# A change to a kernel

A Trainium2 kernel in Tile. Each change is traced through the code before it is run; then its result is given, and at the end why.

## The inputs

From the reference program:

~~~python
kernel_name = 'mk_gnn_ffn_d2_gnn_r16_6a7632'
~~~

The reference program's inputs, by name, type and shape:

~~~text
x: float32 [3125, 256]
src: int32 [50000]
dst: int32 [50000]
L0_gnn_W: float32 [256, 512]
L0_gnn_b: float32 [256]
L0_ffn_Wg: float32 [8, 256]
L0_ffn_bg: float32 [8]
L0_ffn_W1: float32 [8, 1024, 256]
L0_ffn_b1: float32 [8, 1024]
L0_ffn_W2: float32 [8, 256, 1024]
L0_ffn_b2: float32 [8, 256]
L1_gnn_W1: float32 [256, 256]
L1_gnn_W2: float32 [256, 256]
L1_gnn_b: float32 [256]
L1_ffn_router_w: float32 [8, 256]
L1_ffn_w1: float32 [8, 256, 256]
L1_ffn_b1: float32 [8, 256]
L1_ffn_w2: float32 [8, 256, 256]
L1_ffn_b2: float32 [8, 256]
~~~

## The kernel

This version passes the check below. Parts that the changes do not touch are left out, as marked.

~~~python
from contextlib import ExitStack
import concourse.bass as bass
import concourse.tile as tile
from concourse import mybir
from concourse.masks import make_identity
from concourse._compat import with_exitstack
F32 = mybir.dt.float32
F16 = mybir.dt.float16
BF16 = mybir.dt.bfloat16
I32 = mybir.dt.int32
AF = mybir.ActivationFunctionType
OP = mybir.AluOpType
AX = mybir.AxisListType
P = 128
D = 256
N = 3125
# ... lines 17 to 23 stand in the diff
NG = (CD + GE - 1) // GE
GC = 20
NK = (E + T * (P - 1)) // P
KC = 416
NE = 8
H = 1024
HC = H // P
KD = D // P
EPS = 1e-5
assert NK <= KC
S = 256
SH = S // P
# ... lines 36 to 41 stand in the diff
    return bass.AP(tensor=ap.tensor, offset=ap.offset, ap=[[0, P], [1, n]])
@with_exitstack
def gnn_ffn_kernel(ctx: ExitStack, tc: tile.TileContext, x, src_a, src_d, dst_d, dst_row,
                   gW, gb, fWg, fbg, fW1, fb1, fW2, fb2,
                   hW1, hW2, hb, rW, mw1, mb1, mw2, mb2, out):
    nc = tc.nc
    PSUM = bass.MemoryType.PSUM
    const = ctx.enter_context(tc.tile_pool(name="const", bufs=1))
    keep = ctx.enter_context(tc.tile_pool(name="keep", bufs=1))
    small = ctx.enter_context(tc.tile_pool(name="small", bufs=2))
    rows = ctx.enter_context(tc.tile_pool(name="rows", bufs=2))
    psum = ctx.enter_context(tc.tile_pool(name="psum", bufs=2, space=PSUM))
    dram = ctx.enter_context(tc.tile_pool(name="dram", bufs=1, space=bass.MemoryType.DRAM))
    def bank(shape, dtype, tag, bufs=2):
        return psum.tile(shape, dtype, tag=tag, name=tag, bufs=bufs)
    X = keep.tile([P, T, D], F32)
    nc.vector.memset(X[:, T - 1, :], 0.0)
    si_all = keep.tile([P, CD], I32)
    nc.sync.dma_start(out=si_all, in_=src_d)
    di_all = keep.tile([P, CD], I32)
# ... lines 62 to 65 left out
    ident = const.tile([P, P], F32)
# ... lines 67 to 70 left out
    nc.gpsimd.iota(iota_i, pattern=[[1, KC]], base=0, channel_multiplier=0)
    iota_f = const.tile([P, KC], F32)
    nc.vector.tensor_copy(iota_f, iota_i)
    iota_h = const.tile([P, KC], F16)
    nc.vector.tensor_copy(iota_h, iota_i)
    iota_b = const.tile([P, P], BF16)
    nc.vector.tensor_copy(iota_b, iota_i[:, :P])
    before = const.tile([P, NE, NE], F32)
    nc.gpsimd.memset(before, 1.0)
    nc.gpsimd.affine_select(out=before, in_=before, compare_op=OP.is_gt, fill=0.0, base=0,
                            pattern=[[1, NE], [-1, NE]], channel_multiplier=0)
    upper = const.tile([P, P], F32)
    nc.gpsimd.memset(upper, 1.0)
    nc.gpsimd.affine_select(out=upper, in_=upper, compare_op=OP.is_gt, fill=0.0, base=0,
                            pattern=[[1, P]], channel_multiplier=-1)
    upper_b = const.tile([P, P], BF16)
    nc.vector.tensor_copy(upper_b, upper)
    ones_f = const.tile([P, P], F32)
    nc.vector.memset(ones_f, 1.0)
    ones_b = const.tile([P, 1], BF16)
# ... lines 91 to 96 stand in the diff
    nc.vector.tensor_copy(row2, rowi)
    real = const.tile([P, 1], F32)
    nc.vector.tensor_scalar(real, row2[:, 0:1], float(2 * LAST), None, OP.is_lt)
    gWt = const.tile([P, 2 * KD, D], F32)
    nc.scalar.dma_start(out=gWt, in_=gW.rearrange("(k p) o -> p k o", p=P))
    gbt = const.tile([P, D], F32)
    nc.scalar.dma_start(out=gbt, in_=broadcast_rows(gb, D))
    fWgt = const.tile([P, KD, NE], F32)
    nc.scalar.dma_start(out=fWgt, in_=fWg.rearrange("(k p) e -> p k e", p=P))
    fbgt = const.tile([P, NE], F32)
# ... lines 107 to 109 left out
    hW1t = const.tile([P, KD, D], F32)
    nc.scalar.dma_start(out=hW1t, in_=hW1.rearrange("(k p) o -> p k o", p=P))
    hW2t = const.tile([P, KD, D], F32)
    nc.scalar.dma_start(out=hW2t, in_=hW2.rearrange("(k p) o -> p k o", p=P))
    hbt = const.tile([P, D], F32)
    nc.scalar.dma_start(out=hbt, in_=broadcast_rows(hb, D))
    rWt = const.tile([P, KD, NE], F32)
    nc.scalar.dma_start(out=rWt, in_=rW.rearrange("(k p) e -> p k e", p=P))
    mb2t = const.tile([NE, D], F32)
    nc.scalar.dma_start(out=mb2t, in_=mb2)
    deg = keep.tile([P, T], F32)
# ... lines 121 to 123 left out
    with tc.tile_pool(name="edges", bufs=2) as ep:
# ... lines 125 to 136 left out
        spread = ep.tile([P, P, GP], BF16, bufs=1)
        nc.vector.tensor_copy(spread, iota_i[:, :P, None].to_broadcast([P, P, GP]))
        wexp = ep.tile([P, GP], I32, bufs=1)
        nc.gpsimd.iota(wexp, pattern=[[8, GP]], base=3, channel_multiplier=0)
# ... lines 141 to 144 left out
        sums = ep.tile([P, NG, 2, T], F32, bufs=1)
# ... lines 146 to 160 left out
        nc.gpsimd.iota(lanei, pattern=[[0, 1]], base=0, channel_multiplier=1 << 12)
# ... lines 162 to 183 left out
        nc.vector.tensor_reduce(last, key.rearrange("p g t -> p t g"), AX.X, OP.max)
        nc.vector.tensor_scalar(has, last, 0.5, None, OP.is_gt)
        lasti = ep.tile([P, T], I32, bufs=1)
        nc.vector.tensor_copy(lasti, last)
        group = ep.tile([P, T], I32, bufs=1)
        nc.vector.tensor_scalar(group, lasti, 8, None, OP.logical_shift_right)
        nc.vector.tensor_scalar(lasti, lasti, 255, None, OP.bitwise_and)
        nc.vector.tensor_scalar(lasti, lasti, -3.0, 0.0, OP.add, OP.max)
        nc.vector.tensor_scalar(lasti, lasti, 3, None, OP.logical_shift_right)
        chunk = keep.tile([P, T], I32)
# ... lines 194 to 202 stand in the diff
            nc.vector.bn_aggr(mv[:, i, :], st)
        nc.scalar.activation(mv[:, :n, 1], mv[:, :n, 1], AF.Sqrt, bias=eps)
        nc.vector.reciprocal(mv[:, :n, 1], mv[:, :n, 1])
        return mv
    def normed(dst, src, mv, i):
        nc.vector.tensor_scalar(dst, src, mv[:, i, 0:1], mv[:, i, 1:2], OP.subtract, OP.mult)
    node = const.tile([P, T], F32)
    nodei = const.tile([P, T], I32)
    nc.gpsimd.iota(nodei, pattern=[[P, T]], base=0, channel_multiplier=1)
    nc.vector.tensor_copy(node, nodei)
    with tc.tile_pool(name="gnn", bufs=3) as gp:
        for t0, t1 in groups(T, 5):
            ts_ = list(range(t0, t1))
            pick = gp.tile([P, 5, P], F32)
            for t in ts_:
                er = gp.tile([P, 2, P], F32, bufs=6)
                nc.gpsimd.indirect_dma_start(
                    out=er.rearrange("p i l -> p (i l)"), out_offset=None, in_=etab.rearrange("c i l -> c (i l)"),
                    in_offset=bass.IndirectOffsetOnAxis(ap=chunk[:, t:t + 1], axis=0))
# ... lines 222 to 235 left out
            for t in ts_:
# ... lines 237 to 242 left out
                hT = rows.tile([P, 2 * KD, P], F32, name="hT4")
                nc.scalar.copy(hT, pt)
                po = bank([P, D], F32, "y")
# ... lines 246 to 249 left out
    def top2(score, score_exp, comb, best, sel):
        with tc.tile_pool(name="top2", bufs=1) as tp:
            shape = [P, T, NE, NE]
            mine = score[:, :, :, None].to_broadcast(shape)
# ... lines 254 to 261 left out
            nc.vector.tensor_reduce(rank, beat, AX.X, OP.add)
            nc.vector.scalar_tensor_tensor(comb, rank, 1.5, score_exp, OP.is_lt, OP.mult)
            nc.vector.tensor_scalar(best, rank, 0.5, None, OP.is_lt)
            nc.vector.tensor_scalar(sel, rank, 1.5, None, OP.is_lt)
            total = tp.tile([P, T], F32)
            nc.vector.tensor_reduce(total, comb, AX.X, OP.add)
            nc.vector.tensor_scalar(total, total, 1e-12, None, OP.max)
            nc.vector.reciprocal(total, total)
# ... lines 270 to 276 stand in the diff
        else:
            nc.vector.tensor_tensor(score, pl, bias[:, None, :].to_broadcast([P, T, NE]), OP.add)
        high = small.tile([P, T], F32, name="high")
        nc.vector.tensor_reduce(high, score, AX.X, OP.max)
        ex = keep.tile([P, T, NE], F32, tag="ex", name="ex")
        nc.vector.tensor_tensor(ex, score, high[:, :, None].to_broadcast([P, T, NE]), OP.subtract)
        nc.scalar.activation(ex, ex, AF.Exp)
        r = Routed()
        r.comb = keep.tile([P, T, NE], F32, tag="comb", name="comb")
        best = keep.tile([P, T, NE], F32, tag="best", name="best")
# ... lines 287 to 295 left out
        with tc.tile_pool(name="route", bufs=1) as rp:
# ... lines 297 to 324 left out
            place = rp.tile([P, NE, T], F32)
            nc.vector.tensor_sub(place.rearrange("p e t -> p (e t)"), flat, count)
            nc.vector.tensor_add(place, place, pp[:, 0])
            nc.vector.tensor_add(place, place, shift[:, :, None].to_broadcast([P, NE, T]))
            past = rp.tile([1, NS, NE], F32)
            nc.vector.tensor_tensor(past, iota_f[0:1, :NS, None].to_broadcast([1, NS, NE]),
                                    last[0:1, None, :].to_broadcast([1, NS, NE]), OP.is_ge)
            who = rp.tile([1, NS], F32)
            nc.vector.tensor_reduce(who, past, AX.X, OP.add)
            r.expert = small.tile([1, NS], I32, name="expert")
            nc.vector.tensor_scalar(r.expert, who, float(NE - 1), None, OP.min)
# ... lines 336 to 342 stand in the diff
                nc.vector.tensor_reduce(at[:, i, :], got, AX.X, OP.add)
                got = rp.tile([P, T, NE], F32, name="got")
                nc.vector.tensor_mul(got, one[i], r.comb)
                nc.vector.tensor_reduce(r.weight[:, i, :], got, AX.X, OP.add)
            away = rp.tile([P, 1], F32)
            nc.vector.tensor_scalar(away, real, -float(NL * P), float(NL * P), OP.mult, OP.add)
            nc.vector.tensor_scalar(at[:, :, T - 1], at[:, :, T - 1], away, None, OP.add)
            ati = rp.tile([P, 2, T], I32)
            nc.vector.tensor_copy(ati, at)
            qi = rp.tile([P, 2, T], I32)
# ... lines 353 to 358 left out
            pt = bank([P, 2, NL], F32, "tr")
# ... lines 360 to 386 left out
    def add_bias(comb, b2t, t):
        pc = bank([NE, P], F32, "tr")
        nc.tensor.transpose(pc, comb[:, t, :], ident)
        combT = small.tile([NE, P], F32, name="combT")
        nc.scalar.copy(combT, pc)
        pb = bank([P, D], F32, "y")
        nc.tensor.matmul(pb, combT, b2t, start=True, stop=True)
        nc.vector.tensor_add(X[:, t, :], X[:, t, :], pb)
    def norm_and_score(Wt, xtab, also=None):
        pl = bank([P, T, NE], F32, "big")
        for t0, t1 in groups(T, 5):
            mv = norm_stats(lambda t: X[:, t, :], list(range(t0, t1)), "x")
            xn = rows.tile([P, 5, D], F32, name="xn5")
            for t in range(t0, t1):
                normed(xn[:, t - t0, :], X[:, t, :], mv, t - t0)
                pt = bank([P, KD, P], F32, "tr")
                for k in range(KD):
                    nc.tensor.transpose(pt[:, k, :], xn[:, t - t0, k * P:(k + 1) * P], ident)
                hT = rows.tile([P, KD, P], F32, name="hT2")
                nc.scalar.copy(hT, pt)
                for k in range(KD):
                    nc.tensor.matmul(pl[:, t, :], hT[:, k, :], Wt[:, k, :], start=(k == 0), stop=(k == KD - 1))
                if also:
                    also(t, xn[:, t - t0, :])
            nc.sync.dma_start(out=xtab[t0 * P:t1 * P, :].rearrange("(t p) d -> p t d", p=P),
                              in_=xn[:, :t1 - t0, :])
        return pl
    def experts(fp, r, xtab, ytab, W1, b1, W2, nh, act, steps):
        for s0, s1 in groups(NS, 16):
# ... lines 416 to 418 left out
            for s in range(s0, s1):
                e = bass.ds(who[s - s0], 1)
                w1 = fp.tile([P, KD, nh * P], F32, name="w1")
                nc.sync.dma_start(out=w1, in_=W1[e].rearrange("e (k p) h -> p (e k) h", p=P))
                w2 = fp.tile([P, nh, D], F32, name="w2")
# ... lines 424 to 427 left out
                for j in range(SH):
                    c = s * SH + j
                    g = fp.tile([P, D], F32, name="g", bufs=6)
                    nc.gpsimd.indirect_dma_start(
                        out=g, out_offset=None, in_=xtab,
                        in_offset=bass.IndirectOffsetOnAxis(ap=r.take[:, c:c + 1], axis=0))
# ... lines 434 to 438 left out
                for c0, c1 in groups(nh, 2):
                    ph = bank([P, 2, S], F32, "big")
                    for c in range(c0, c1):
# ... lines 442 to 444 left out
                        nc.scalar.activation(h[:, c, :], ph[:, c - c0, :], act, bias=bt[:, 0, c:c + 1])
                for j in range(SH):
                    py = bank([P, D], F32, "y")
                    for c in range(nh):
                        nc.tensor.matmul(py, h[:, c, j * P:(j + 1) * P], w2[:, c, :],
                                         start=(c == 0), stop=(c == nh - 1))
                    ys = fp.tile([P, D], F32, name="ys", bufs=4)
                    nc.vector.tensor_copy(ys, py)
                    c = s * SH + j
                    nc.gpsimd.indirect_dma_start(
# ... lines 455 to 466 stand in the diff
            for t in range(t0, t1):
                n = P if t < T - 1 else LAST
                for i in range(2):
                    nc.vector.scalar_tensor_tensor(X[:n, t, :], y2[:n, t - t0, i, :], r.weight[:n, i, t:t + 1],
                                                   X[:n, t, :], OP.mult, OP.add)
            if done:
# ... lines 473 to 682 stand in the diff
        c = -(-a.size // n)
        return np.pad(a, (0, n * c - a.size), constant_values=-1).reshape(c, n).T
    return {
        "x": i["x"],
        "src_a": lanes(i["src"], LA),
        "src_d": lanes(i["src"], P),
        "dst_d": lanes(i["dst"], P),
        "dst_row": i["dst"].reshape(E, 1),
# ... lines 691 to 722 left out
~~~

## The check

Each version is built for the chip and then run in the instruction-level simulator with its race detector on. The run must end, and the outputs must be finite and agree with the reference within bounds. A version can fail by a data race, a semaphore race, a deadlock, NaN or inf, wrong values, a read of memory that it has not written, or a refusal by the build. The simulator fills memory that was never written with NaN and refuses most reads of bytes that still belong to an earlier tile. Tile gives a tile its slot at its first write; tiles of one tag take their slots in the order in which the code first writes them, while other ready work may be reordered; a deadlock over slots is found when the kernel is built.

## Change 1, to the kernel above

~~~diff
--- before.py
+++ after.py
@@ -17,7 +17,7 @@
 T = (N + P - 1) // P
 LAST = N - (T - 1) * P
 E = 50000
-LA = P
+LA = 1
 CD = (E + P - 1) // P
 GE = 31
 GP = GE + 1
@@ -36,6 +36,12 @@
 NS = (2 * N + NE * (S - 1)) // S
 NL = 64
 assert NS * SH <= NL
+W = 4
+GT = P // W
+GW = (T * GT + P - 1) // P
+B = 32
+NB = (E - P) // B + 2
+BL = (E + B - 1) // B
 def groups(n, size):
     return [(a, min(a + size, n)) for a in range(0, n, size)]
 def broadcast_rows(ap, n):
@@ -91,6 +97,8 @@
     nc.vector.memset(ones_b, 1.0)
     all_b = const.tile([P, P], BF16)
     nc.vector.memset(all_b, 1.0)
+    zero_b = const.tile([P, 2 * D], BF16)
+    nc.vector.memset(zero_b, 0.0)
     rowi = const.tile([P, 2], I32)
     nc.gpsimd.iota(rowi, pattern=[[1, 2]], base=0, channel_multiplier=2)
     row2 = const.tile([P, 2], F32)
@@ -194,9 +202,10 @@
         nc.vector.scalar_tensor_tensor(chunk, group, float(GE), lasti, OP.mult, OP.add)
         nc.scalar.activation(deg, deg, AF.Sqrt)
         nc.vector.reciprocal(deg, deg)
-    def norm_stats(get, tiles_, tag):
+    def norm_stats(get, tiles_, tag, mv=None):
         n = len(tiles_)
-        mv = small.tile([P, T, 2], F32, tag="mv" + tag, name="mv" + tag)
+        if mv is None:
+            mv = small.tile([P, T, 2], F32, tag="mv" + tag, name="mv" + tag)
         for i, t in enumerate(tiles_):
             st = small.tile([P, 6], F32, tag="st", name="st", bufs=4)
             nc.vector.bn_stats(st, get(t))
@@ -270,7 +279,7 @@
             nc.vector.tensor_mul(comb, comb, total[:, :, None].to_broadcast([P, T, NE]))
     class Routed:
         pass
-    def route(pl, bias, softmax_first):
+    def route(pl, bias, softmax_first, layer):
         score = keep.tile([P, T, NE], F32, tag="score", name="score")
         if bias is None:
             nc.vector.tensor_copy(score, pl)
@@ -336,7 +345,7 @@
             one = [best, rp.tile([P, T, NE], F32, name="second")]
             nc.vector.tensor_sub(one[1], sel, best)
             at = rp.tile([P, 2, T], F32)
-            r.weight = keep.tile([P, 2, T], F32, tag="weight", name="weight")
+            r.weight = keep.tile([P, 2, T], F32, tag=f"weight{layer}", name="weight")
             for i in range(2):
                 got = rp.tile([P, T, NE], F32, name="got")
                 nc.vector.tensor_mul(got, one[i], place.rearrange("p e t -> p t e"))
@@ -455,12 +464,13 @@
                         out=ytab, out_offset=bass.IndirectOffsetOnAxis(ap=r.put[:, c:c + 1], axis=0),
                         in_=ys, in_offset=None, bounds_check=2 * N - 1, oob_is_err=False)
                 steps()
-    def combined(fp, r, ytab, done=None):
-        for t0, t1 in groups(T, 5):
-            y2 = fp.tile([P, 5, 2, D], F32, name="y2")
+    def combined(fp, r, ytab, done=None, size=5):
+        for t0, t1 in groups(T, size):
+            y2 = fp.tile([P, size, 2, D], F32, name="y2")
             whole = min(t1, T - 1)
-            nc.sync.dma_start(out=y2[:, :whole - t0],
-                              in_=ytab[2 * t0 * P:2 * whole * P, :].rearrange("(t p i) d -> p t i d", p=P, i=2))
+            if whole > t0:
+                nc.sync.dma_start(out=y2[:, :whole - t0],
+                                  in_=ytab[2 * t0 * P:2 * whole * P, :].rearrange("(t p i) d -> p t i d", p=P, i=2))
             if t1 == T:
                 nc.sync.dma_start(out=y2[:LAST, T - 1 - t0],
                                   in_=ytab[2 * (T - 1) * P:2 * N, :].rearrange("(p i) d -> p i d", i=2))
@@ -473,210 +483,376 @@
                 done(t0, t1)
     xtab = dram.tile([T * P, D], F32, name="xtab")
     ytab = dram.tile([2 * N, D], F32, name="ytab")
-    routed = route(norm_and_score(fWgt, xtab), fbgt, False)
+    routed = route(norm_and_score(fWgt, xtab), fbgt, False, 1)
     for t in range(T):
         add_bias(routed.comb, fb2t, t)
-    idx = keep.tile([P, KC], I32)
-    local = keep.tile([P, KC], F32)
-    dtile = keep.tile([1, KC], I32)
-    with tc.tile_pool(name="ffn", bufs=2) as fp, tc.tile_pool(name="sort", bufs=1) as sp:
-        def work(tag, dtype, n=CD):
-            return sp.tile([P, KC], dtype, tag=tag, name=tag)[:, :n]
-        def sort_steps():
-            di = di_all
-            si = si_all
-            ti = work("i2", I32)
-            nc.vector.tensor_scalar(ti, di, 7, None, OP.arith_shift_right)
-            tb = sp.tile([P, CD], BF16)
-            nc.vector.tensor_copy(tb, ti)
-            hot = sp.tile([P, CD, T], BF16)
-            pcnt = bank([T, CD], F32, "sa", 1)
-            for a, b in groups(CD, 4 * GC):
-                n = b - a
-                nc.vector.tensor_tensor(hot[:, a:b], tb[:, a:b, None].to_broadcast([P, n, T]),
-                                        iota_b[:, None, :T].to_broadcast([P, n, T]), OP.is_equal)
-                for c in range(a, b):
-                    nc.tensor.matmul(pcnt[:, c:c + 1], hot[:, c, :], ones_b, start=True, stop=True)
+    wtab = dram.tile([NB, 2, P], I32, name="wtab")
+    atab = dram.tile([T, P, T * P], BF16, name="atab")
+    itab = dram.tile([GW * P, W], F32, name="itab")
+    missed = keep.tile([1, 1], I32)
+    some_in = keep.tile([P, T], F32)
+    def count_steps(sp):
+        for i, a in enumerate((src_a, dst_row)):
+            nc.sync.dma_start(out=wtab[:NB - 1, i, :],
+                              in_=bass.AP(tensor=a.tensor, offset=a.offset, ap=[[B, NB - 1], [1, P]]))
+            nc.sync.dma_start(out=wtab[NB - 1:, i, :],
+                              in_=bass.AP(tensor=a.tensor, offset=a.offset + E - P, ap=[[P, 1], [1, P]]))
+        qs = sp.tile([P, GW, P], BF16)
+        cs = sp.tile([P, GW, P], BF16)
+        with tc.tile_pool(name="windows", bufs=1) as wp:
+            nf = (BL + P - 1) // P
+            fi = wp.tile([P, nf], I32)
+            nc.vector.memset(fi, 1 << 20)
+            nc.sync.dma_start(out=fi[:, :nf - 1], in_=bass.AP(tensor=dst_row.tensor, offset=dst_row.offset,
+                                                              ap=[[B, P], [B * P, nf - 1]]))
+            nc.sync.dma_start(out=fi[:BL - (nf - 1) * P, nf - 1:],
+                              in_=bass.AP(tensor=dst_row.tensor, offset=dst_row.offset + (nf - 1) * B * P,
+                                          ap=[[B, BL - (nf - 1) * P], [1, 1]]))
+            ff = wp.tile([P, nf], F32)
+            nc.vector.tensor_copy(ff, fi)
+            firsti = wp.tile([P, GW * P], I32)
+            nc.gpsimd.iota(firsti, pattern=[[W, GW * P]], base=0, channel_multiplier=0)
+            first = wp.tile([P, GW * P], F16)
+            nc.vector.tensor_copy(first, firsti)
+            pm = bank([P, GW], F32, "sa", 1)
+            nc.tensor.matmul(pm, all_b, zero_b[:, :GW], start=True, stop=False)
+            for j in range(nf):
+                less = wp.tile([P, GW * P], BF16, name="less", bufs=2)
+                nc.vector.tensor_scalar(less, first, ff[:, j:j + 1], None, OP.is_gt)
+                for g in range(GW):
+                    nc.tensor.matmul(pm[:, g:g + 1], less[:, g * P:(g + 1) * P], ones_b, start=False,
+                                     stop=(j == nf - 1 and g == GW - 1))
+            begin_i = wp.tile([P, GW], I32)
+            begin = wp.tile([P, GW], F32)
+            nc.vector.tensor_scalar(begin, pm, -1.0, 0.0, OP.add, OP.max)
+            nc.vector.tensor_scalar(begin_i, begin, float(NB - 1), None, OP.min)
+            win = wp.tile([P, GW, 2, P], I32)
+            for g in range(GW):
+                nc.gpsimd.indirect_dma_start(
+                    out=win[:, g].rearrange("p i l -> p (i l)"), out_offset=None,
+                    in_=wtab.rearrange("c i l -> c (i l)"),
+                    in_offset=bass.IndirectOffsetOnAxis(ap=begin_i[:, g:g + 1], axis=0))
+            yield
+            group = wp.tile([P, GW], I32)
+            nc.gpsimd.iota(group, pattern=[[P, GW]], base=0, channel_multiplier=1)
+            q = wp.tile([P, GW, P], I32, name="w0")
+            nc.vector.tensor_scalar(q, win[:, :, 0, :], P - 1, None, OP.bitwise_and)
+            qf = wp.tile([P, GW, P], F32)
+            nc.vector.tensor_copy(qf, q)
+            hi = wp.tile([P, GW, P], I32, name="w0")
+            nc.vector.tensor_scalar(hi, win[:, :, 0, :], 7 - (W.bit_length() - 1), -W, OP.arith_shift_right,
+                                    OP.bitwise_and)
+            of = wp.tile([P, GW, P], I32, name="w1")
+            nc.vector.tensor_scalar(of, win[:, :, 1, :], W.bit_length() - 1, None, OP.arith_shift_right)
+            nc.vector.tensor_tensor(of, of, group[:, :, None].to_broadcast([P, GW, P]), OP.is_equal)
+            low = wp.tile([P, GW, P], I32, name="w2")
+            nc.vector.tensor_scalar(low, win[:, :, 1, :], W - 1, None, OP.bitwise_and)
+            code = wp.tile([P, GW, P], F32)
+            nc.vector.scalar_tensor_tensor(code, hi, 1.0, low, OP.add, OP.add)
+            nc.vector.tensor_mul(code, code, of)
+            nc.vector.tensor_scalar(code, code, -1.0, None, OP.add)
+            lowf = wp.tile([P, GW, P], F32, name="w0")
+            nc.vector.scalar_tensor_tensor(lowf, low, -float(W), of, OP.add, OP.mult)
+            into = wp.tile([P, GW, W], F32)
+            for r in range(W):
+                same = wp.tile([P, GW, P], F32, bufs=2)
+                nc.vector.tensor_scalar(same, lowf, float(r - W), None, OP.is_equal)
+                nc.vector.tensor_reduce(into[:, :, r], same, AX.X, OP.add)
+            nc.sync.dma_start(out=itab.rearrange("(g p) w -> p g w", p=P), in_=into)
+            degin = wp.tile([P, T], F32)
+            nc.sync.dma_start(out=degin, in_=itab.rearrange("g w -> (g w)")[:T * P].rearrange("(t p) -> p t", p=P))
+            nc.vector.tensor_scalar(some_in, degin, 0.5, None, OP.is_gt)
+            all_in = wp.tile([P, 1], F32)
+            nc.vector.tensor_reduce(all_in, degin, AX.X, OP.add)
+            pa = bank([1, 1], F32, "sb", 1)
+            nc.tensor.matmul(pa, all_in, ones_f[:, 0:1], start=True, stop=True)
+            nc.vector.tensor_scalar(missed, pa, -1.0, float(E), OP.mult, OP.add)
+            yield
+            for g0, g1 in groups(GW, 4):
+                for dst, src in ((qs, qf), (cs, code)):
+                    pt = bank([P, 4, P], F32, "tr")
+                    for g in range(g0, g1):
+                        nc.tensor.transpose(pt[:, g - g0, :], src[:, g, :], ident)
+                    nc.scalar.copy(dst[:, g0:g1, :], pt[:, :g1 - g0, :])
+        qs, cs = (a.rearrange("p g l -> p (g l)") for a in (qs, cs))
+        yield
+        C = W * T
+        with tc.tile_pool(name="onehots", bufs=2) as hp:
+            for t in range(T):
+                mine = slice(t * GT, (t + 1) * GT)
+                hq = hp.tile([P, GT, P], BF16, bufs=2)
+                nc.vector.tensor_tensor(hq, qs[:, mine, None].to_broadcast([P, GT, P]),
+                                        iota_b[:, None, :].to_broadcast([P, GT, P]), OP.is_equal)
+                hc = hp.tile([P, GT, C], BF16, bufs=2)
+                nc.vector.tensor_tensor(hc, cs[:, mine, None].to_broadcast([P, GT, C]),
+                                        iota_b[:, None, :C].to_broadcast([P, GT, C]), OP.is_equal)
+                at = hp.tile([P, T, P], BF16, bufs=2)
+                for g in range(0, GT, 4):
+                    pa = bank([P, 4, T, W], F32, "sb" if g % 8 else "sa", 1)
+                    for j in range(4):
+                        nc.tensor.matmul(pa[:, j], hq[:, g + j, :], hc[:, g + j, :], start=True, stop=True)
+                    nc.scalar.copy(at[:, :, W * g:W * (g + 4)].rearrange("p i (g w) -> p i g w", w=W),
+                                   pa.rearrange("p g i w -> p i g w"))
+                nc.scalar.dma_start(out=atab[t], in_=at.rearrange("p i d -> p (i d)"))
                 yield
-            cnt = work("f0", F32)[:T]
-            nc.vector.tensor_copy(cnt, pcnt)
-            run, step, turn = cnt, 1, ["f1", "f2"]
-            while step < CD:
-                nxt = work(turn[0], F32)[:T]
-                turn.reverse()
-                nc.vector.tensor_copy(nxt[:, :step], run[:, :step])
-                nc.vector.tensor_add(nxt[:, step:], run[:, step:], run[:, :CD - step])
-                run = nxt
-                step *= 2
-            full = sp.tile([T, 1], F32)
-            nc.vector.tensor_scalar(full, run[:, CD - 1:CD], float(P - 1), None, OP.add)
-            fulli = sp.tile([T, 1], I32)
-            nc.vector.tensor_copy(fulli, full)
-            nc.vector.tensor_scalar(fulli, fulli, 7, None, OP.arith_shift_right)
-            used = sp.tile([T, 1], F32)
-            nc.vector.tensor_copy(used, fulli)
-            pfirst = bank([T, 1], F32, "tr")
-            nc.tensor.matmul(pfirst, upper[:T, :T], used, start=True, stop=True)
-            first = sp.tile([T, 1], F32)
-            nc.vector.tensor_copy(first, pfirst)
-            end = sp.tile([T, 1], F32)
-            nc.vector.tensor_add(end, first, used)
-            past = work("f4", F32, KC)[:T]
-            nc.vector.tensor_scalar(past, iota_f[:T, :], end, None, OP.is_ge)
-            ptile = bank([1, KC], F32, "tr")
-            nc.tensor.matmul(ptile, ones_f[:T, 0:1], past, start=True, stop=True)
-            nc.vector.tensor_scalar(dtile, ptile, float(T - 1), None, OP.min)
-            start = sp.tile([T, 1], F32)
-            nc.vector.tensor_scalar(start, first, float(P), 1.0, OP.mult, OP.add)
-            base = work("f3", F32)[:T]
-            nc.vector.tensor_sub(base, run, cnt)
-            nc.vector.tensor_scalar(base, base, start, None, OP.add)
-            yield
-            place = work("f4", F32)
-            for i, (a, b) in enumerate(groups(CD, GC)):
-                n = b - a
-                spread = sp.tile([T, GC, T], F32, bufs=2)
-                nc.vector.tensor_tensor(spread[:, :n], base[:, a:b, None].to_broadcast([T, n, T]),
-                                        ident[:T, None, :T].to_broadcast([T, n, T]), OP.mult)
-                pr = bank([P, GC, T], F32, "tr")
-                nc.tensor.matmul(pr[:, :n], upper_b, hot[:, a:b], start=True, stop=False)
-                nc.tensor.matmul(pr[:, :n], ones_f[:T, :], spread[:, :n], start=False, stop=True)
-                mine = sp.tile([P, GC, T], F32, bufs=2)
-                nc.vector.tensor_tensor(mine[:, :n], pr[:, :n], hot[:, a:b], OP.mult)
-                nc.vector.tensor_reduce(place[:, a:b], mine[:, :n], AX.X, OP.add)
-                if i % 4 == 3:
-                    yield
-            nc.vector.tensor_scalar(place, place, -1.0, None, OP.add)
-            pi = work("i3", I32)
-            nc.vector.tensor_copy(pi, place)
-            ki = work("i2", I32)
-            nc.vector.tensor_scalar(ki, pi, 7, None, OP.arith_shift_right)
-            to_chunk = work("f0", F32)
-            nc.vector.tensor_copy(to_chunk, ki)
-            nc.vector.tensor_scalar(pi, pi, P - 1, None, OP.bitwise_and)
-            to_lane = work("f1", F32)
-            nc.vector.tensor_copy(to_lane, pi)
-            hi = work("i2", I32)
-            nc.vector.tensor_scalar(hi, si, 2, None, OP.arith_shift_right)
-            one = work("f2", F32)
-            nc.vector.tensor_copy(one, hi)
-            nc.vector.tensor_scalar(si, si, 3, None, OP.bitwise_and)
-            nc.vector.tensor_scalar(di, di, P - 1, None, OP.bitwise_and)
-            two = work("f3", F32)
-            nc.vector.tensor_scalar(two, di, 4.0, 4.0, OP.mult, OP.add)
-            nc.vector.tensor_add(two, two, si)
-            yield
-            p1 = bank([P, KC], F32, "sa", 1)
-            p2 = bank([P, KC], F32, "sb", 1)
-            for c in range(CD):
-                a1 = sp.tile([P, P], F16, bufs=3)
-                nc.vector.tensor_scalar(a1, iota_h[:, :P], to_lane[:, c:c + 1], one[:, c:c + 1],
-                                        OP.is_equal, OP.mult)
-                a2 = sp.tile([P, P], F16, bufs=3)
-                nc.vector.tensor_scalar(a2, iota_h[:, :P], to_lane[:, c:c + 1], two[:, c:c + 1],
-                                        OP.is_equal, OP.mult)
-                kh = sp.tile([P, KC], F16, bufs=3)
-                nc.vector.tensor_scalar(kh, iota_h, to_chunk[:, c:c + 1], None, OP.is_equal)
-                nc.tensor.matmul(p1, a1, kh, start=(c == 0), stop=(c == CD - 1))
-                nc.tensor.matmul(p2, a2, kh, start=(c == 0), stop=(c == CD - 1))
-                if c % 10 == 9:
-                    yield
-            got2 = work("i0", I32, KC)
-            nc.vector.tensor_copy(got2, p2)
-            low = work("i1", I32, KC)
-            nc.vector.tensor_scalar(low, got2, 3, None, OP.bitwise_and)
-            nc.vector.scalar_tensor_tensor(idx, p1, 4.0, low, OP.mult, OP.add)
-            nc.vector.tensor_scalar(got2, got2, 2, None, OP.arith_shift_right)
-            nc.vector.tensor_scalar(local, got2, -1.0, None, OP.add)
-        sorting = sort_steps()
-        def steps():
-            next(sorting, None)
-            next(sorting, None)
-        experts(fp, routed, xtab, ytab, fW1, fb1, fW2, HC, AF.Relu, steps)
-        for _ in sorting:
+    with tc.tile_pool(name="ffn", bufs=2) as fp, tc.tile_pool(name="count", bufs=1) as sp:
+        counting = count_steps(sp)
+        experts(fp, routed, xtab, ytab, fW1, fb1, fW2, HC, AF.Relu, lambda: next(counting, None))
+        for _ in counting:
             pass
-    with tc.tile_pool(name="comb1", bufs=2) as fp:
-        combined(fp, routed, ytab)
-    with tc.tile_pool(name="gnn2", bufs=1) as gp:
-        feat = gp.tile([P, T, D], F32)
-        table = dram.tile([N, D + 1], F32)
-        for t0, t1 in groups(T, 5):
-            mv = norm_stats(lambda t: X[:, t, :], list(range(t0, t1)), "x")
-            for t in range(t0, t1):
-                normed(feat[:, t, :], X[:, t, :], mv, t - t0)
-                row = rows.tile([P, D + 1], F32, name="row")
-                nc.vector.memset(row[:, D:], 1.0)
-                nc.vector.tensor_scalar(row[:, :D], feat[:, t, :], deg[:, t:t + 1], None, OP.mult)
-                n = P if t < T - 1 else LAST
-                nc.sync.dma_start(out=table[t * P:t * P + n, :], in_=row[:n, :])
-        acc = gp.tile([P, T, D + 1], F32)
-        nc.vector.memset(acc, 0.0)
-        GK = 16
-        for k0, k1 in groups(NK, GK):
-            _, at = nc.values_load_multi_w_load_instructions(
-                dtile[0:1, k0:k1], engines=[mybir.EngineType.DVE], min_val=0, max_val=T - 1,
-                skip_runtime_bounds_check_because="a count of tiles, held to T - 1")
-            for k in range(k0, k1):
-                g = gp.tile([P, D + 1], F32, bufs=12)
-                nc.gpsimd.indirect_dma_start(
-                    out=g, out_offset=None, in_=table,
-                    in_offset=bass.IndirectOffsetOnAxis(ap=idx[:, k:k + 1], axis=0))
-                to = gp.tile([P, P], F32, bufs=4)
-                nc.vector.tensor_scalar(to, iota_f[:, :P], local[:, k:k + 1], None, OP.is_equal)
-                ps = bank([P, D + 1], F32, "y" if k % 2 else "big")
-                nc.tensor.matmul(ps, to, g, start=True, stop=True)
-                into = acc[:, bass.ds(at[k - k0], 1), :]
-                nc.vector.tensor_add(into, into, ps[:, None, :])
-        for t0, t1 in groups(T, 5):
-            emb = gp.tile([P, 5, D], F32, bufs=2)
-            sq = gp.tile([P, 5, 1], F32, bufs=2)
-            some = gp.tile([P, 5, 1], F32, bufs=2)
-            nc.vector.tensor_scalar(some[:, :t1 - t0], acc[:, t0:t1, D:], 0.5, None, OP.is_gt)
-            for t in range(t0, t1):
-                i = t - t0
-                s = acc[:, t, :D]
-                both = rows.tile([P, 2, D], F32, name="both")
-                nc.vector.scalar_tensor_tensor(both[:, 0, :], s, deg[:, t:t + 1], feat[:, t, :],
-                                               OP.mult, OP.add)
-                nc.vector.scalar_tensor_tensor(both[:, 1, :], s, deg[:, t:t + 1], feat[:, t, :],
-                                               OP.mult, OP.mult)
-                pt = bank([P, 2 * KD, P], F32, "tr")
-                for k in range(2 * KD):
-                    nc.tensor.transpose(pt[:, k, :], both[:, k // KD, (k % KD) * P:(k % KD + 1) * P], ident)
-                hT = rows.tile([P, 2 * KD, P], F32, name="hT4")
-                nc.scalar.copy(hT, pt)
-                po = bank([P, D], F32, "y")
-                for k in range(2 * KD):
-                    nc.tensor.matmul(po, hT[:, k, :], (hW1t if k < KD else hW2t)[:, k % KD, :],
-                                     start=(k == 0), stop=(k == 2 * KD - 1))
-                nc.vector.scalar_tensor_tensor(emb[:, i, :], po, some[:, i, :], hbt, OP.mult, OP.add)
-                nc.vector.scalar_tensor_tensor(emb[:, i, :], emb[:, i, :], 0.01, emb[:, i, :],
-                                               OP.mult, OP.max)
-                junk = rows.tile([P, D], F32, name="junk")
-                nc.scalar.activation(junk, emb[:, i, :], AF.Square, accum_out=sq[:, i, :])
-            n = t1 - t0
-            nc.scalar.activation(sq[:, :n], sq[:, :n], AF.Sqrt)
-            nc.vector.tensor_scalar(sq[:, :n], sq[:, :n], 1e-12, None, OP.max)
-            nc.vector.reciprocal(sq[:, :n], sq[:, :n])
-            for t in range(t0, t1):
-                nc.vector.scalar_tensor_tensor(X[:, t, :], emb[:, t - t0, :], sq[:, t - t0, :],
-                                               X[:, t, :], OP.mult, OP.add)
-    xtab = dram.tile([T * P, D], F32, name="xtab2")
-    ytab = dram.tile([2 * N, D], F32, name="ytab2")
-    routed = route(norm_and_score(rWt, xtab, lambda t, xn: nc.gpsimd.tensor_add(X[:, t, :], X[:, t, :], xn)),
-                   None, True)
-    for t in range(T):
-        add_bias(routed.comb, mb2t, t)
-    def store(t0, t1):
-        whole = min(t1, T - 1)
-        if whole > t0:
-            nc.sync.dma_start(out=out[t0 * P:whole * P, :].rearrange("(t p) d -> p t d", p=P),
-                              in_=X[:, t0:whole, :])
-        if t1 == T:
-            nc.sync.dma_start(out=out[(T - 1) * P:, :], in_=X[:LAST, T - 1, :])
-    with tc.tile_pool(name="ffn2", bufs=3) as fp:
-        experts(fp, routed, xtab, ytab, mw1, mb1, mw2, KD, AF.Gelu, lambda: None)
-        combined(fp, routed, ytab, store)
+    def dense(gp, t, i, s, feat, some, emb, sq):
+        both = rows.tile([P, 2, D], F32, name="both")
+        nc.vector.scalar_tensor_tensor(both[:, 0, :], s, deg[:, t:t + 1], feat, OP.mult, OP.add)
+        nc.vector.scalar_tensor_tensor(both[:, 1, :], s, deg[:, t:t + 1], feat, OP.mult, OP.mult)
+        pt = bank([P, 2 * KD, P], F32, "tr")
+        for k in range(2 * KD):
+            nc.tensor.transpose(pt[:, k, :], both[:, k // KD, (k % KD) * P:(k % KD + 1) * P], ident)
+        hT = rows.tile([P, 2 * KD, P], F32, name="hT4")
+        nc.scalar.copy(hT, pt)
+        po = bank([P, D], F32, "y")
+        for k in range(2 * KD):
+            nc.tensor.matmul(po, hT[:, k, :], (hW1t if k < KD else hW2t)[:, k % KD, :],
+                             start=(k == 0), stop=(k == 2 * KD - 1))
+        nc.vector.scalar_tensor_tensor(emb[:, i, :], po, some, hbt, OP.mult, OP.add)
+        nc.vector.scalar_tensor_tensor(emb[:, i, :], emb[:, i, :], 0.01, emb[:, i, :], OP.mult, OP.max)
+        junk = rows.tile([P, D], F32, name="junk")
+        nc.scalar.activation(junk, emb[:, i, :], AF.Square, accum_out=sq[:, i, :])
+    def unit(emb, sq, t0, t1):
+        n = t1 - t0
+        nc.scalar.activation(sq[:, :n], sq[:, :n], AF.Sqrt)
+        nc.vector.tensor_scalar(sq[:, :n], sq[:, :n], 1e-12, None, OP.max)
+        nc.vector.reciprocal(sq[:, :n], sq[:, :n])
+        for t in range(t0, t1):
+            nc.vector.scalar_tensor_tensor(X[:, t, :], emb[:, t - t0, :], sq[:, t - t0, :],
+                                           X[:, t, :], OP.mult, OP.add)
+    def second_by_counts():
+        with tc.tile_pool(name="gnn2", bufs=1) as gp, tc.tile_pool(name="comb1", bufs=2) as fp:
+            stats = gp.tile([P, T, 2], F32)
+            parts = gp.tile([P, T, 3, D], BF16)
+            def split(t0, t1):
+                mv = norm_stats(lambda t: X[:, t, :], list(range(t0, t1)), "x", stats[:, t0:t1, :])
+                scale = small.tile([P, 5], F32, name="scale")
+                nc.vector.tensor_mul(scale[:, :t1 - t0], mv[:, :t1 - t0, 1], deg[:, t0:t1])
+                for t in range(t0, t1):
+                    row = rows.tile([P, D], F32, name="srow", bufs=3)
+                    nc.vector.tensor_scalar(row, X[:, t, :], mv[:, t - t0, 0:1], scale[:, t - t0:t - t0 + 1],
+                                            OP.subtract, OP.mult)
+                    nc.scalar.copy(parts[:, t, 0, :], row)
+                    rest = rows.tile([P, D], F32, name="rest", bufs=3)
+                    nc.vector.tensor_sub(rest, row, parts[:, t, 0, :])
+                    nc.scalar.copy(parts[:, t, 1, :], rest)
+                    nc.gpsimd.tensor_sub(parts[:, t, 2, :], rest, parts[:, t, 1, :])
+            at = {}
+            def load(t):
+                at[t] = gp.tile([P, T, P], BF16, name="at", bufs=8)
+                nc.sync.dma_start(out=at[t].rearrange("p i d -> p (i d)"), in_=atab[t])
+            for t in range(8):
+                load(t)
+            combined(fp, routed, ytab, split, 3)
+            pend = []
+            state = {}
+            def finish_tile(t, s):
+                t0 = t - t % 5
+                if t == t0:
+                    state["emb"] = gp.tile([P, 5, D], F32, name="emb", bufs=2)
+                    state["sq"] = gp.tile([P, 5, 1], F32, name="sq", bufs=2)
+                feat = rows.tile([P, D], F32, name="feat")
+                normed(feat, X[:, t, :], stats, t)
+                dense(gp, t, t - t0, s, feat, some_in[:, t:t + 1], state["emb"], state["sq"])
+                if t % 5 == 4:
+                    unit(state["emb"], state["sq"], t0, t + 1)
+            pairs = groups(T, 2)
+            for batch in [pairs[:4]] + [[p] for p in pairs[4:]]:
+                for a, b in batch:
+                    for t in range(a, b):
+                        if t >= 8:
+                            load(t)
+                sums = {a: bank([P, 2, D], F32, ("big", "big", "sa", "sb")[a // 2 % 4], 2 if a // 2 % 4 < 2 else 1)
+                        for a, b in batch}
+                for a, b in batch:
+                    nc.tensor.matmul(sums[a].rearrange("p t d -> p (t d)"), all_b, zero_b, start=True, stop=False)
+                for i in range(T):
+                    for a, b in batch:
+                        for t in range(a, b):
+                            for k in range(3):
+                                nc.tensor.matmul(sums[a][:, t - a, :], at[t][:, i, :], parts[:, i, k, :],
+                                                 start=False,
+                                                 stop=(i == T - 1 and k == 2 and t == b - 1))
+                for a, b in batch:
+                    for t in range(a, b):
+                        finish_tile(t, sums[a][:, t - a, :])
+    def second_by_edges():
+        idx = keep.tile([P, KC], I32)
+        local = keep.tile([P, KC], F32)
+        dtile = keep.tile([1, KC], I32)
+        with tc.tile_pool(name="sort", bufs=1) as sp:
+            def work(tag, dtype, n=CD):
+                return sp.tile([P, KC], dtype, tag=tag, name=tag)[:, :n]
+            def sort_steps():
+                di = di_all
+                si = si_all
+                ti = work("i2", I32)
+                nc.vector.tensor_scalar(ti, di, 7, None, OP.arith_shift_right)
+                tb = sp.tile([P, CD], BF16)
+                nc.vector.tensor_copy(tb, ti)
+                hot = sp.tile([P, CD, T], BF16)
+                pcnt = bank([T, CD], F32, "sa", 1)
+                for a, b in groups(CD, 4 * GC):
+                    n = b - a
+                    nc.vector.tensor_tensor(hot[:, a:b], tb[:, a:b, None].to_broadcast([P, n, T]),
+                                            iota_b[:, None, :T].to_broadcast([P, n, T]), OP.is_equal)
+                    for c in range(a, b):
+                        nc.tensor.matmul(pcnt[:, c:c + 1], hot[:, c, :], ones_b, start=True, stop=True)
+                cnt = work("f0", F32)[:T]
+                nc.vector.tensor_copy(cnt, pcnt)
+                run, step, turn = cnt, 1, ["f1", "f2"]
+                while step < CD:
+                    nxt = work(turn[0], F32)[:T]
+                    turn.reverse()
+                    nc.vector.tensor_copy(nxt[:, :step], run[:, :step])
+                    nc.vector.tensor_add(nxt[:, step:], run[:, step:], run[:, :CD - step])
+                    run = nxt
+                    step *= 2
+                full = sp.tile([T, 1], F32)
+                nc.vector.tensor_scalar(full, run[:, CD - 1:CD], float(P - 1), None, OP.add)
+                fulli = sp.tile([T, 1], I32)
+                nc.vector.tensor_copy(fulli, full)
+                nc.vector.tensor_scalar(fulli, fulli, 7, None, OP.arith_shift_right)
+                used = sp.tile([T, 1], F32)
+                nc.vector.tensor_copy(used, fulli)
+                pfirst = bank([T, 1], F32, "tr")
+                nc.tensor.matmul(pfirst, upper[:T, :T], used, start=True, stop=True)
+                first = sp.tile([T, 1], F32)
+                nc.vector.tensor_copy(first, pfirst)
+                end = sp.tile([T, 1], F32)
+                nc.vector.tensor_add(end, first, used)
+                past = work("f4", F32, KC)[:T]
+                nc.vector.tensor_scalar(past, iota_f[:T, :], end, None, OP.is_ge)
+                ptile = bank([1, KC], F32, "tr")
+                nc.tensor.matmul(ptile, ones_f[:T, 0:1], past, start=True, stop=True)
+                nc.vector.tensor_scalar(dtile, ptile, float(T - 1), None, OP.min)
+                start = sp.tile([T, 1], F32)
+                nc.vector.tensor_scalar(start, first, float(P), 1.0, OP.mult, OP.add)
+                base = work("f3", F32)[:T]
+                nc.vector.tensor_sub(base, run, cnt)
+                nc.vector.tensor_scalar(base, base, start, None, OP.add)
+                place = work("f4", F32)
+                for i, (a, b) in enumerate(groups(CD, GC)):
+                    n = b - a
+                    spread = sp.tile([T, GC, T], F32, bufs=2)
+                    nc.vector.tensor_tensor(spread[:, :n], base[:, a:b, None].to_broadcast([T, n, T]),
+                                            ident[:T, None, :T].to_broadcast([T, n, T]), OP.mult)
+                    pr = bank([P, GC, T], F32, "tr")
+                    nc.tensor.matmul(pr[:, :n], upper_b, hot[:, a:b], start=True, stop=False)
+                    nc.tensor.matmul(pr[:, :n], ones_f[:T, :], spread[:, :n], start=False, stop=True)
+                    mine = sp.tile([P, GC, T], F32, bufs=2)
+                    nc.vector.tensor_tensor(mine[:, :n], pr[:, :n], hot[:, a:b], OP.mult)
+                    nc.vector.tensor_reduce(place[:, a:b], mine[:, :n], AX.X, OP.add)
+                nc.vector.tensor_scalar(place, place, -1.0, None, OP.add)
+                pi = work("i3", I32)
+                nc.vector.tensor_copy(pi, place)
+                ki = work("i2", I32)
+                nc.vector.tensor_scalar(ki, pi, 7, None, OP.arith_shift_right)
+                to_chunk = work("f0", F32)
+                nc.vector.tensor_copy(to_chunk, ki)
+                nc.vector.tensor_scalar(pi, pi, P - 1, None, OP.bitwise_and)
+                to_lane = work("f1", F32)
+                nc.vector.tensor_copy(to_lane, pi)
+                hi = work("i2", I32)
+                nc.vector.tensor_scalar(hi, si, 2, None, OP.arith_shift_right)
+                one = work("f2", F32)
+                nc.vector.tensor_copy(one, hi)
+                nc.vector.tensor_scalar(si, si, 3, None, OP.bitwise_and)
+                nc.vector.tensor_scalar(di, di, P - 1, None, OP.bitwise_and)
+                two = work("f3", F32)
+                nc.vector.tensor_scalar(two, di, 4.0, 4.0, OP.mult, OP.add)
+                nc.vector.tensor_add(two, two, si)
+                p1 = bank([P, KC], F32, "sa", 1)
+                p2 = bank([P, KC], F32, "sb", 1)
+                for c in range(CD):
+                    a1 = sp.tile([P, P], F16, bufs=3)
+                    nc.vector.tensor_scalar(a1, iota_h[:, :P], to_lane[:, c:c + 1], one[:, c:c + 1],
+                                            OP.is_equal, OP.mult)
+                    a2 = sp.tile([P, P], F16, bufs=3)
+                    nc.vector.tensor_scalar(a2, iota_h[:, :P], to_lane[:, c:c + 1], two[:, c:c + 1],
+                                            OP.is_equal, OP.mult)
+                    kh = sp.tile([P, KC], F16, bufs=3)
+                    nc.vector.tensor_scalar(kh, iota_h, to_chunk[:, c:c + 1], None, OP.is_equal)
+                    nc.tensor.matmul(p1, a1, kh, start=(c == 0), stop=(c == CD - 1))
+                    nc.tensor.matmul(p2, a2, kh, start=(c == 0), stop=(c == CD - 1))
+                got2 = work("i0", I32, KC)
+                nc.vector.tensor_copy(got2, p2)
+                low = work("i1", I32, KC)
+                nc.vector.tensor_scalar(low, got2, 3, None, OP.bitwise_and)
+                nc.vector.scalar_tensor_tensor(idx, p1, 4.0, low, OP.mult, OP.add)
+                nc.vector.tensor_scalar(got2, got2, 2, None, OP.arith_shift_right)
+                nc.vector.tensor_scalar(local, got2, -1.0, None, OP.add)
+            sort_steps()
+        with tc.tile_pool(name="comb1", bufs=2) as fp:
+            combined(fp, routed, ytab)
+        with tc.tile_pool(name="gnn2", bufs=1) as gp:
+            feat = gp.tile([P, T, D], F32)
+            table = dram.tile([N, D + 1], F32)
+            for t0, t1 in groups(T, 5):
+                mv = norm_stats(lambda t: X[:, t, :], list(range(t0, t1)), "x")
+                for t in range(t0, t1):
+                    normed(feat[:, t, :], X[:, t, :], mv, t - t0)
+                    row = rows.tile([P, D + 1], F32, name="row")
+                    nc.vector.memset(row[:, D:], 1.0)
+                    nc.vector.tensor_scalar(row[:, :D], feat[:, t, :], deg[:, t:t + 1], None, OP.mult)
+                    n = P if t < T - 1 else LAST
+                    nc.sync.dma_start(out=table[t * P:t * P + n, :], in_=row[:n, :])
+            acc = gp.tile([P, T, D + 1], F32)
+            nc.vector.memset(acc, 0.0)
+            GK = 16
+            for k0, k1 in groups(NK, GK):
+                _, at = nc.values_load_multi_w_load_instructions(
+                    dtile[0:1, k0:k1], engines=[mybir.EngineType.DVE], min_val=0, max_val=T - 1,
+                    skip_runtime_bounds_check_because="a count of tiles, held to T - 1")
+                for k in range(k0, k1):
+                    g = gp.tile([P, D + 1], F32, bufs=12)
+                    nc.gpsimd.indirect_dma_start(
+                        out=g, out_offset=None, in_=table,
+                        in_offset=bass.IndirectOffsetOnAxis(ap=idx[:, k:k + 1], axis=0))
+                    to = gp.tile([P, P], F32, bufs=4)
+                    nc.vector.tensor_scalar(to, iota_f[:, :P], local[:, k:k + 1], None, OP.is_equal)
+                    ps = bank([P, D + 1], F32, "y" if k % 2 else "big")
+                    nc.tensor.matmul(ps, to, g, start=True, stop=True)
+                    into = acc[:, bass.ds(at[k - k0], 1), :]
+                    nc.vector.tensor_add(into, into, ps[:, None, :])
+            for t0, t1 in groups(T, 5):
+                emb = gp.tile([P, 5, D], F32, bufs=2)
+                sq = gp.tile([P, 5, 1], F32, bufs=2)
+                some = gp.tile([P, 5, 1], F32, bufs=2)
+                nc.vector.tensor_scalar(some[:, :t1 - t0], acc[:, t0:t1, D:], 0.5, None, OP.is_gt)
+                for t in range(t0, t1):
+                    dense(gp, t, t - t0, acc[:, t, :D], feat[:, t, :], some[:, t - t0, :], emb, sq)
+                unit(emb, sq, t0, t1)
+    def second_feed_forward():
+        xtab = dram.tile([T * P, D], F32, name="xtab2")
+        ytab = dram.tile([2 * N, D], F32, name="ytab2")
+        routed = route(norm_and_score(rWt, xtab, lambda t, xn: nc.gpsimd.tensor_add(X[:, t, :], X[:, t, :], xn)),
+                       None, True, 2)
+        for t in range(T):
+            add_bias(routed.comb, mb2t, t)
+        def store(t0, t1):
+            whole = min(t1, T - 1)
+            if whole > t0:
+                nc.sync.dma_start(out=out[t0 * P:whole * P, :].rearrange("(t p) d -> p t d", p=P),
+                                  in_=X[:, t0:whole, :])
+            if t1 == T:
+                nc.sync.dma_start(out=out[(T - 1) * P:, :], in_=X[:LAST, T - 1, :])
+        with tc.tile_pool(name="ffn2", bufs=3) as fp:
+            experts(fp, routed, xtab, ytab, mw1, mb1, mw2, KD, AF.Gelu, lambda: None)
+            combined(fp, routed, ytab, store)
+    lost = nc.values_load(missed[0:1, 0:1], min_val=0, max_val=E,
+                          skip_runtime_bounds_check_because="edges less those found, each at most once")
+    with tc.If(lost == 0) as found:
+        second_by_counts()
+        second_feed_forward()
+    with found.Else():
+        second_by_edges()
+        second_feed_forward()
 def _layout(i):
     import numpy as np
     def lanes(a, n):
~~~

### Trace

1. Hunks in order.
 - `LA = 1`: `src_a` becomes `[1, E]`, edges in order.
 - Constants: W=4, T=25, GT=32, GW=(800+127)//128=7, B=32, NB=49872//32+2=1560, BL=1563.
 - `zero_b`: 1024 bytes in `const`.
 - `norm_stats` takes an optional `mv`.
 - `route` takes `layer`; the tag becomes `weight1` or `weight2`.
 - `combined` takes `size` and guards an empty DMA.
 - New DRAM tiles `wtab`, `atab`, `itab`; new kept tiles `missed`, `some_in`.
 - `count_steps` replaces `sort_steps` inside `experts`, on tags `sa`, `sb`, `tr`.
 - `dense` and `unit` are factored out; `second_by_counts` is new; the sorting moves into `second_by_edges`.
 - `tc.If(lost == 0)` and `Else` each hold one path and the second feed-forward.

2. `LA`. Who else reads `src_a`? No printed old line does; `si_all` loads `src_d`. Lines 125 to 136 and most of 141 to 183 are left out and could read it. No fault rests on them.

3. `wtab`. Rows 0..1558 start at 32·i; the last is 49856, ending at 49984, below 50000. Row 1559 starts at 49872 and ends at 50000. All rows and both `i` are written before the gather, which indexes at most `float(NB - 1)`.

4. `fi`. nf=13. Twelve columns reach 127·32+11·4096=49120. The last has 27 rows from 49152 and ends at 49984. The other lanes keep 2^20 from the memset, so every lane is written. `first` is F16 with values up to 4·895=3580; above 2048 F16 steps by 2, and multiples of 4 stay exact.

5. `pm`. The zero matmul with `start=True` covers columns 0..6 on all 128 partitions and sets the bits. The 13·7 column matmuls have `start=False` and add. The Trainium skill's PSUM page states that a matmul without the first flag adds where the bit is set, so no column is overwritten. `pm` holds the only `sa` slot, and its reader is the next vector operation. A count of 1560 gives `begin` 1559, whose block starts at 49888, inside the window from 49872. Counts up to 1563 clamp to the same row.

6. Code arithmetic. 7-2=5, so `hi` = (src>>5)&-4 = 4·(src>>7). Both operations of that instruction are bitwise. Code = 4·(src tile)+(dst&3), at most 24·4+3=99, below C=100; non-members get -1. All are exact in BF16. `w0` serves `q`, then `hi`, then `lowf`: `q`'s last reader `qf` precedes `hi`, and `hi`'s last reader `code` precedes `lowf`, so a one-slot tag has no cycle.

7. Counts. `lowf` is low-4 for members and 0 otherwise, so `r - W` in -4..-1 matches members only. `into` fills all 896·4 entries of `itab`; `degin` reads the first 3200 of them. An edge counts only in its own destination's group and one window names a position once, so `missed` lies in 0..E. If destinations are unsorted or a group overflows its window, `missed` is positive and the edge path runs.

8. Transposes. Groups (0,4) and (4,7): each `pt` fills at most four 512-byte pieces of one bank, and the second copy takes `pt[:, :3, :]`. `qs` becomes `[lane, group]`; slice t covers groups 32t to 32t+31, at most 800 of 896.

9. `at`. For t=0, g=0 uses `sa` and g=4 uses `sb`. Each `pa[:, j]` is 25·4=100 columns against `hc`'s 100. Is a `[P, 25, 4]` output against `[P, 100]` accepted? Element counts agree; no printed line decides a shape check, so it stays a small risk. Four starts in one bank touch disjoint columns and nothing accumulates afterwards, so cleared bits cost no data. The copy has three free dims on each side, in matching order i, g, w, and writes columns 4g to 4g+15; eight trips cover all 128.

10. Pools. `windows` opens at the first `steps()` and closes at the third; `onehots` then opens. NS=8290//256=32 calls against 28 yields, so both close before `count` and `ffn` do. Nesting holds unless left-out lines of `experts` open a pool.

11. `combined(..., 3)`. Trips (0,3)…(21,24),(24,25). On the last, whole=24=t0 and the new guard skips the empty DMA. Lanes 53 and up of that `y2` are never written, and `[:n]` with n=53 never reads them. `y2` is allocated with `size`, so the index t-t0 fits.

12. `split` on tile 24. X lanes 53..127 were set by the opening memset and then updated. Could `deg` there be infinite? A zero count times infinity would spread NaN to every row of the sum. The old code already multiplied those lanes by `deg` in `both`, and router matmuls read X afterwards; the code that fills `deg` is left out, so this cannot be called a fault.

13. Slots in `second_by_counts`. `load(0..7)` takes all eight `at` slots. The first batch is pairs a=0,2,4,6 on `big`,`big`,`sa`,`sb`: exactly 2+1+1. Matmuls for all 25 i use at[0..7], and only then are the sums drained by `finish_tile`. Next, load(8) and load(9) follow at[0] and at[1]'s last reads, and a=8 takes `big` after sums[0]'s. Last batch: a=24 has one tile, takes index 12%4=0, and its stop falls on t=24. Banks total tr 2, y 2, big 2, sa 1, sb 1 = 8. No cycle appears.

14. Accumulation. The zero matmul writes all 512 columns, a full bank; the 150 later matmuls add into halves. For a=24 the unused half holds zeros. `s` enters a vector instruction as its only PSUM tensor, with `feat` in SBUF. The GpSimd subtraction touches SBUF only.

15. Order on X. `parts` and `stats` for all tiles are made before any sum completes. `feat` for tile t reads X before `unit` changes it, since `unit` runs at t%5==4 after all five. t=24 satisfies that, so every tile gets its update.

16. Space. `gnn2` plus `comb1`: 38400+51200+10240+12288+about 300 = 112 KB. Printed parts of `const`, `keep`, `rows` and `small` come to about 91 KB. That is near 203 KB against about 208 KiB (about 212,800 bytes); left-out tiles prevent an exact total. It remains a real risk.

17. Branches. `weight1` is read by both branches and keeps its own slot, while `weight2` is new in each. The `score`, `ex` and `comb` tiles of layer 1 have their printed reads before the If. `missed` is written before its load. `Else` follows `If` directly. `di_all` and `si_all` are overwritten only in the `Else` branch, after all other printed readers of their old values.

18. Weighing. No printed line yields a race, an unwritten read or a wrong value. The riskiest new access is the sum over `parts` against `atab`, closed by the full-bank zero matmul and the eight-slot `at` order. What remains is a build refusal over space or an operand shape. The forecast is a pass.

Verdict before the run: it passes the check (chance of passing: 70 in 100).

### Result

The version passed the check. It also gave the right result on a Trainium2 chip.

## Why change 1 passed

A near version deadlocked:

~~~text
DeadlockException: Deadlock detected!
Tile got_9668 (needed by I-9669, InstTensorTensor from kernel.py::349) is waiting for a slot of tag 'got' (without tag= or offset=, a tile's tag is its name) of pool 'route' (bufs=1); all of that tag's slots are held by got_9665.
Tile weight_9661 (needed by I-9667, InstTensorReduce from kernel.py::353) is waiting for a slot of tag 'weight' (without tag= or offset=, a tile's tag is its name) of pool 'keep' (bufs=1); all of that tag's slots are held by weight_1926.
If the tiles on a line above must be live at the same time, raise bufs= for their tag or give some of them another tag.
  line 891, in kernel: with tile.TileContext(nc) as tc:
~~~

From that version to this one (the hunks that bear on the fault; 4 others are left out):

~~~diff
--- before.py
+++ after.py
@@ -278,5 +280,5 @@
     class Routed:
         pass
-    def route(pl, bias, softmax_first):
+    def route(pl, bias, softmax_first, layer):
         score = keep.tile([P, T, NE], F32, tag="score", name="score")
         if bias is None:
@@ -344,5 +346,5 @@
             nc.vector.tensor_sub(one[1], sel, best)
             at = rp.tile([P, 2, T], F32)
-            r.weight = keep.tile([P, 2, T], F32, tag="weight", name="weight")
+            r.weight = keep.tile([P, 2, T], F32, tag=f"weight{layer}", name="weight")
             for i in range(2):
                 got = rp.tile([P, T, NE], F32, name="got")
@@ -482,5 +484,5 @@
     xtab = dram.tile([T * P, D], F32, name="xtab")
     ytab = dram.tile([2 * N, D], F32, name="ytab")
-    routed = route(norm_and_score(fWgt, xtab), fbgt, False)
+    routed = route(norm_and_score(fWgt, xtab), fbgt, False, 1)
     for t in range(T):
         add_bias(routed.comb, fb2t, t)
@@ -829,5 +833,5 @@
         ytab = dram.tile([2 * N, D], F32, name="ytab2")
         routed = route(norm_and_score(rWt, xtab, lambda t, xn: nc.gpsimd.tensor_add(X[:, t, :], X[:, t, :], xn)),
-                       None, True)
+                       None, True, 2)
         for t in range(T):
             add_bias(routed.comb, mb2t, t)
~~~

The easiest place to break is the kept routing weights across the two branches. Layer 1's `r.weight` is written before the If and read by `combined(fp, routed, ytab, split, 3)` inside the If and again by `combined(fp, routed, ytab)` inside the Else, so its slot stays held until the If and Else end. In between, the If branch's `second_feed_forward` calls `route`, which writes a new weight tile. `tag=f"weight{layer}"` gives that tile another slot.

The near version used `tag="weight"`, with bufs=1. Its message says so directly: `weight_9661` waits for the slot held by `weight_1926`. The `got` line follows: `got_9665` holds the other slot, and I-9667, the reduce that needs `weight_9661`, is likely its reader. That holder's last reader in the Else comes after the waiter is code reading; the message names only holder and waiter.

In the kernel before the change, one tag was enough because layer 1's `combined` stood wholly before the second `route`. `weight2` is safe in both branches, since the If branch's readers end before the Else writes it.

The rule, from the code and message: a one-slot tag cannot take a new tile inside an If or Else when an older one is written before them and read inside. The near version produced no program, so none of its code was run, and the four hunks left out were not tested by it.

The trace in hindsight. Step 17 decided it: "`weight1` is read by both branches and keeps its own slot". It did not say that one shared tag would deadlock, and step 18 ranked the `atab` sum as riskiest instead.

Step 7 is false in "If destinations are unsorted or a group overflows its window, `missed` is positive": swapping two edges of one group inside its window leaves every edge counted and `missed` 0.

The result settles the doubts on the `pa[:, j]` shape (step 9), on space (step 16) and on infinite `deg` for these inputs (step 12). Steps 2, 10, 12 and 16 rested partly on left-out lines. The recounts of 1560 windows, 32 calls against 28 yields, 150 matmuls for a pair of two tiles (75 for the last, single tile) and eight banks hold.

To carry over. When straight-line code is moved into an If and an Else, list each one-slot tile written before them and read inside; any tile of the same tag written inside needs, for instance, its own tag or a further slot.
